# A change to a kernel

A Trainium2 kernel in raw Bass. Each change is traced through the code before it is run; then its result is given, and at the end why.

## The inputs

From the reference program:

~~~python
kernel_name = 'mk_flamingo_gated_d4_seqx_r8_942a25'
~~~

The reference program's inputs, by name, type and shape:

~~~text
x: float32 [32, 128, 128]
ctx_1024: float32 [32, 128, 128]
mask_BxSxS2_if1: int32 [32, 128, 128]
mask_1x1xSxS2_bf1: bool [1, 1, 128, 128]
g_xattn: float32 [4]
g_ffn: float32 [4]
L0_xattn_w_q: float32 [128, 128]
L0_xattn_w_k: float32 [128, 128]
L0_xattn_w_v: float32 [128, 128]
L0_xattn_w_o: float32 [128, 128]
L0_xattn_b_o: float32 [128]
L0_ffn_gate_w: float32 [8, 128]
L0_ffn_gate_bias: float32 [8]
L0_ffn_w1: float32 [8, 128, 128]
L0_ffn_w3: float32 [8, 128, 128]
L0_ffn_w2: float32 [8, 128, 128]
L0_ffn_sw1: float32 [256, 128]
L0_ffn_sw3: float32 [256, 128]
L0_ffn_sw2: float32 [128, 256]
L1_xattn_Wq: float32 [128, 128]
L1_xattn_bq: float32 [128]
L1_xattn_Wk: float32 [128, 128]
L1_xattn_bk: float32 [128]
L1_xattn_Wv: float32 [128, 128]
L1_xattn_bv: float32 [128]
L1_xattn_Wo: float32 [128, 128]
L1_xattn_bo: float32 [128]
L1_ffn_Wq: float32 [16, 64, 128]
L1_ffn_Wk: float32 [16, 64, 128]
L1_ffn_Wv: float32 [8, 64, 128]
L1_ffn_Ws: float32 [16, 8, 128]
L1_ffn_Wd: float32 [16, 8, 128]
L1_ffn_Wo: float32 [8, 128, 64]
L2_xattn_ig_kernel: float32 [384, 4]
L2_xattn_ig_bias: float32 [4]
L2_xattn_fg_kernel: float32 [384, 4]
L2_xattn_fg_bias: float32 [4]
L2_xattn_outnorm_weight: float32 [4, 32]
L2_ffn_w1: float32 [512, 128]
L2_ffn_conv_w: float32 [512, 1, 3]
L2_ffn_conv_b: float32 [512]
L2_ffn_w2: float32 [128, 512]
L3_xattn_Wq: float32 [128, 128]
L3_xattn_bq: float32 [128]
L3_xattn_Wk: float32 [128, 128]
L3_xattn_bk: float32 [128]
L3_xattn_Wv: float32 [128, 128]
L3_xattn_bv: float32 [128]
L3_xattn_Wo: float32 [128, 128]
L3_xattn_bo: float32 [128]
L3_xattn_W1: float32 [128, 512]
L3_xattn_b1: float32 [512]
L3_xattn_W2: float32 [512, 128]
L3_xattn_b2: float32 [128]
L3_xattn_ln1_g: float32 [128]
L3_xattn_ln1_b: float32 [128]
L3_xattn_ln2_g: float32 [128]
L3_xattn_ln2_b: float32 [128]
L3_ffn_gate_w: float32 [16, 128]
L3_ffn_bias_e: float32 [16]
L3_ffn_up_w: float32 [16, 64, 128]
L3_ffn_down_w: float32 [16, 128, 64]
L3_ffn_shared_up: float32 [256, 128]
L3_ffn_shared_down: float32 [128, 256]
~~~

## The kernel

This version passes the check below. Parts that the changes do not touch are left out, as marked.

~~~python
import itertools
from contextlib import ExitStack
import numpy as np
import concourse.bass as bass
from concourse import mybir
F32 = mybir.dt.float32
BF16 = mybir.dt.bfloat16
I32 = mybir.dt.int32
U8 = mybir.dt.uint8
ALU = mybir.AluOpType
ACT = mybir.ActivationFunctionType
AX = mybir.AxisListType
B, S, D = 32, 128, 128
G = 2
LANES = 2
TURNS = B // (G * LANES)
T = G * S
H, DH = 16, 8
HQ = 4
NEG = -1.0e30
LN_EPS = 1e-5
E0, F0 = 8, 2
# ... lines 23 to 26 left out
TG = S // 16
E3, I3 = 16, 64
ROUND = 1.5 * 2.0 ** 23
A0, M0, A1, SW, ML, CF, WA, M3 = range(8)
TURN, SHIFT = 39873, 1339
BEATS_PE = (
# ... lines 33 to 43 left out
BEATS_ACT = (
# ... lines 45 to 51 left out
BEATS_DVE = (
# ... lines 53 to 62 left out
BEATS_POOL = (
    56292, 62108, 65236, 78903, 83359, 84939, 84939, 88197, 90116, 92203, 92980,)
BEATS_SP = (
    -178284, -178284, -178193, -178193, -177326, -177326, -177326, -177009, -177009, -176487, -175517, -168289, -168289,
    -167984, -167955, -167955, -167775, -166618, -166580, -166580, -160674, -145843,)
SPARES = (
# ... lines 69 to 74 left out
Y_A0, Y_M0, Y_A1, Y_SW, Y_CF, Y_WA, Y_WF, Y_M3 = range(8)
# ... lines 76 to 91 left out
    def __init__(self, sems, per):
        self.sems, self.per = sems, per
    def __getitem__(self, k):
        return self.sems[k]
    def n(self, i, j=0):
        return i * self.per + j + 1
class Ticks:
    def __init__(self, sems):
        self.sems, self.n = sems, [0] * len(sems)
    def __getitem__(self, k):
        return self.sems[k]
    def up(self, k):
        self.n[k] += 1
        return self.sems[k]
# ... lines 106 to 117 left out
    at, cols = 0, {}
    for name, n in sizes.items():
        cols[name] = (at, n)
        at += n
    return cols, at
COLS, NCOLS = weight_columns()
ROWS_STEPS = 9
BIAS_ROWS = dict(bo0=(0, 0), bv1=(0, 128), bo1=(0, 256), bv3=(0, 384), bo3=(32, 0), fb2_3=(32, 128), convb=(64, 0))
def b3(ap, n=G):
    return ap.rearrange("p (b c) -> p b c", b=n)
def bc(ap, axis, n):
    a = ap.unsqueeze(axis)
    shape = list(a.shape)
    shape[axis] = n
    return a.broadcast_to(shape)
def cols(n, width=128):
    return slice(n * width, (n + 1) * width)
def build(nc, x_in, ctx_in, ctxT_in, mask0_in, mask1_in, w_in, pick_in, out):
    with ExitStack() as ctx:
        def sb(name, cols, dt=F32, parts=128):
            return ctx.enter_context(nc.sbuf_tensor(name, [parts, cols], dt))
        def pair(name, cols, dt=F32):
            return [sb(f"{name}_{k}", cols, dt) for k in range(LANES)]
        def sem(name):
            return ctx.enter_context(nc.semaphore(name))
        def signal(name, per):
            return Signal([sem(f"{name}_{k}") for k in range(LANES)], per)
        s_w0, s_w1, s_w2 = sem("w0_loaded"), sem("w1_loaded"), sem("w2_loaded")
        s_setup, s_gates, s_rows = sem("setup"), sem("gates"), sem("rows")
        s_wsum, s_wtot, s_wscale, s_quant = sem("wsum"), sem("wtot"), sem("wscale"), sem("quant")
        ctx_ld, x_ld, out_st = signal("ctx_ld", 48), signal("x_ld", 16), signal("out_st", 16)
        x_up = signal("x_up", 8)
        ve, pw = signal("ve", 11), signal("pw", 11)
        xn_ok, xnT_ps, xnT_ok = signal("xn_ok", 9), signal("xnT_ps", 12), signal("xnT_ok", 12)
        y_ps = signal("y_ps", 8)
        k_ps, k_ok, v_ps, v_ok, q_ps, q_ok = (signal(n, 3) for n in ("k_ps", "k_ok", "v_ps", "v_ok", "q_ps", "q_ok"))
        s_ps, nm_ok, p_ok = signal("s_ps", 25), signal("nm_ok", 25), signal("p_ok", 25)
        pT_ps, pT_ok, o_ps = signal("pT_ps", 25), signal("pT_ok", 25), signal("o_ps", 25)
        ov_ok, ot_ps, o_ok = signal("ov_ok", 4), signal("ot_ps", 4), signal("o_ok", 5)
        lg_ps, lg_ok, sg_ok = signal("lg_ps", 4), signal("lg_ok", 2), signal("sg_ok", 5)
        ac_ps, th_ok, h_ok = signal("ac_ps", 22), signal("th_ok", 12), signal("h_ok", 20)
        gp_ok, gT_ps, gT_ok = signal("gp_ok", 2), signal("gT_ps", 2), signal("gT_ok", 2)
        wd_ps, hw_ok = signal("wd_ps", 16), signal("hw_ok", 16)
        tile_ps, tile_ok = signal("tile_ps", 22), signal("tile_ok", 22)
        mx_ok, oa_ok = signal("mx_ok", 3), signal("oa_ok", 8)
        mx_st, sc_ld, dx_ok = signal("mx_st", 48), signal("sc_ld", 16), signal("dx_ok", 3)
        pv_st, pv_ld, mc_ld = ([signal(f"{n}{b}", 16) for b in range(G)] for n in ("pv_st", "pv_ld", "mc_ld"))
        vm_ps, vm_ok, ut_ps, ut_ok = (signal(n, 2) for n in ("vm_ps", "vm_ok", "ut_ps", "ut_ok"))
        vm_ld, o_ld = ([signal(f"{n}{b}", 16) for b in range(G)] for n in ("vm_ld", "o_ld"))
        vm_st, o_st = signal("vm_st", 32), signal("o_st", 64)
        dg_ok, a_ps, an_ok, d_ok = signal("dg_ok", 2), signal("a_ps", 3), signal("an_ok", 3), signal("d_ok", 3)
        c_ps, c_ok, cT_ps, cT_ok = signal("c_ps", 2), signal("c_ok", 4), signal("cT_ps", 4), signal("cT_ok", 4)
        h_ps = signal("h_ps", 1)
        vt, at, = Ticks([sem(f"dve_step_{k}") for k in range(LANES)]), Ticks([sem(f"act_step_{k}") for k in range(LANES)])
        banks = [ctx.enter_context(nc.psum_tensor(f"banks{i}", [128, 1024], F32)) for i in range(4)]
        wt = sb("w_sb", NCOLS)
        def w(name, a=0, b=None):
            start, n = COLS[name]
            return wt[:, start + a:start + (n if b is None else b)]
        m1_ld = sb("m1_ld", 128, U8)
        identb, ones, causb = sb("identb", 128, BF16), sb("ones", 128), sb("causb", 128, BF16)
        mb1 = sb("mb1", 128, BF16)
        onesb, rowsb = sb("onesb", 128, BF16), sb("rowsb", 512, BF16, 67)
        tg = sb("tg", 8)
        half = sb("half", 8)
        bq1s = sb("bq1s", 2)
# ... lines 184 to 186 left out
        ident = w("ident")
        pick0b = sb("pick0b", E0, BF16)
        pick3b = sb("pick3b", E3 // 2 * 128, BF16, 3 * E3)
        qk = pair("qk", 2 * 8 * T)
        gpart = pair("gpart", G * 128, BF16)
        gateT = pair("gateT", T, BF16)
# ... lines 193 to 199 left out
        P, PT = [p[:, 0:1024] for p in PP], [p[:, 1024:2048] for p in PP]
# ... lines 201 to 205 left out
        def scratch(name, *shape):
            return [nc.dram_tensor(f"{name}_{k}", (G, S) + shape, F32).ap() for k in range(LANES)]
# ... lines 208 to 224 left out
        def bank(k, n):
            return banks[2 * k + n // 2][:, cols(n % 2, 512)]
        def add_bias(pe, acc, name, in_group=False):
            row, col = BIAS_ROWS[name]
            n = acc.shape[1]
            return pe.matmul(acc, onesb[row:row + 3, :], rowsb[row:row + 3, col:col + n], start=False, stop=True,
                             skip_group_check=in_group)
        spares = [itertools.cycle(SPARES) for _ in range(LANES)]
        def spare(pe, k, n, c=0):
            for _ in range(next(spares[k])):
                pe.matmul(bank(k, n)[:, cols(c, T)], identb[:, :], bc(identb[:, :], 1, G), start=True, stop=True,
                          skip_group_check=True)
        def pe_turn(pe, k, i, j, src, n):
            spare(pe, k, n)
            pe.wait_ge(xn_ok[k], xn_ok.n(i, j))
            for b in range(G):
                e = pe.transpose(bank(k, n)[:, cols(b)], src[:, cols(b)], ident)
            e.then_inc(xnT_ps[k], 1)
        def pe_small_attention(pe, k, i, s):
            stage = (A0, A1)[s]
            wq, wk, wv, wo = (w(n + str(s)) for n in ("wq", "wk", "wv", "wo"))
            yield
            spare(pe, k, 3)
            if s == 0:
                pe.wait_ge(ctx_ld[k], 48 * (i + 1))
            if i + s:
                pe.wait_ge(x_up[k], x_up.n(i, stage - 1))
            pe.matmul(bank(k, 0)[:, 0:T], wk, ctxT[k][:, :], start=True, stop=True).then_inc(k_ps[k], 1)
            for b in range(G):
                o = bank(k, 1)[:, cols(b)]
                e = pe.matmul(o, ctxT[k][:, cols(b)], wv, start=True, stop=s == 0)
                if s == 1:
                    e = add_bias(pe, o, "bv1")
            e.then_inc(v_ps[k], 1)
            yield
            pe_turn(pe, k, i, (XN_A0, XN_A1)[s], xn[k], 2)
            yield
            spare(pe, k, 3)
            pe.wait_ge(xnT_ok[k], xnT_ok.n(i, (XT_A0, XT_A1)[s]))
            pe.matmul(bank(k, 3)[:, 0:T], wq, xnT[k][:, :], start=True, stop=True).then_inc(q_ps[k], 1)
            km = qk[k][:, 0:G * 512].rearrange("p (b n) -> p b n", b=G)
            v4 = va[k][:, 0:G * H * 32].rearrange("p (b h d) -> p b h d", b=G, h=H)
            mask = [mb0[k][:, cols(b)] if s == 0 else mb1[:, :] for b in range(G)]
            def scores(p):
                b, first = p // 2, 2 * (p % 2)
# ... lines 270 to 274 left out
                for c in range(2):
                    if p:
                        pe.wait_ge(p_ok[k], p_ok.n(i, 8 * s + 2 * p - 2 + c))
                    pe.matmul(bank(k, c), identb[:, :], bc(mask[b], 1, HQ), start=True, stop=False, skip_group_check=True)
                for c in range(2):
                    rows = cols(first + c, 32)
                    pe.matmul(bank(k, c), qT[k][rows, cols(b)], km[rows, b, :], start=False, stop=True,
                              skip_group_check=True).then_inc(s_ps[k], 1)
            def values(u):
                b, g = divmod(u, 4)
                if u == 4:
                    pe.wait_ge(ov_ok[k], ov_ok.n(i, 2 * s))
                if g < 3:
                    spare(pe, k, 3, 1)
                pe.wait_ge(pT_ok[k], pT_ok.n(i, 8 * s + u))
                for j in range(HQ):
                    e = pe.matmul(bank(k, 3)[32 * j:32 * j + 32, cols(g)], v4[:, b, HQ * g + j, :],
                                  PT[k][:, 512 * (u % 2) + 128 * j:][:, 0:128], start=True, stop=True,
                                  tile_position=(0, 32 * j))
                e.then_inc(o_ps[k], 1)
            def turn_out(b):
                n = 2 * b
                spare(pe, k, n)
                pe.wait_ge(ov_ok[k], ov_ok.n(i, 2 * s + b))
                for g in range(4):
                    e = pe.transpose(bank(k, n)[:, cols(g)], oTu[k][:, cols(g)], ident)
                e.then_inc(ot_ps[k], 1)
# ... lines 302 to 328 left out
            for b in range(G):
                o = bank(k, 1)[:, cols(b)]
                pe.matmul(o, oT[k][:, cols(b)], wo, start=True, stop=False)
                e = add_bias(pe, o, ("bo0", "bo1")[s])
            e.then_inc(y_ps[k], 1)
        def pe_turn_map(pe, k, i, first, u):
            if u >= 1:
                pe.wait_ge(pT_ok[k], pT_ok.n(i, first + u - 1))
            spare(pe, k, 2)
            pe.wait_ge(p_ok[k], p_ok.n(i, first + u))
            for j in range(HQ):
                e = pe.transpose(bank(k, 2)[:, cols(j)], P[k][:, 512 * (u % 2) + 128 * j:][:, 0:128], ident)
            e.then_inc(pT_ps[k], 1)
        def pe_mixture0(pe, k, i):
            yield
            pe_turn(pe, k, i, XN_M0, xn[k], 0)
            if i == 0 and k == 0:
                pe.wait_ge(s_wsum, 2)
                pe.matmul(bank(k, 3)[:, 0:2], ones[:, :], wstat[:, 2:4], start=True, stop=True).then_inc(s_wtot, 1)
# ... lines 348 to 350 left out
            for b in range(G):
                e = pe.matmul(bank(k, 1)[:, cols(b, E0)], xnT[k][:, cols(b)], w("gw0"), start=True, stop=True)
            e.then_inc(lg_ps[k], 1)
            for n in range(E0 + F0):
                yield
                if n == 0 and i == 0 and k == 0:
                    pe.wait_ge(s_wscale, 1)
                if n == 3:
                    pe.wait_ge(lg_ok[k], lg_ok.n(i))
                if n >= 4:
                    pe.wait_ge(h_ok[k], h_ok.n(i, n - 4))
                hb = bank(k, (2, 3, 0, 1)[n % 4])
                pe.matmul(hb[:, 0:T], w("w1_0", n * 128, (n + 1) * 128), xnT[k][:, :], start=True, stop=True)
                pe.matmul(hb[:, T:2 * T], w("w3_0", n * 128, (n + 1) * 128), xnT[k][:, :], start=True,
                          stop=True).then_inc(ac_ps[k], 1)
            yield
            pe.wait_ge(h_ok[k], h_ok.n(i, 8))
            spare(pe, k, 2)
            pe_turn_gates(pe, k, i, 0)
            yield from pe_weighed_sum(pe, k, i, 0, [pick0b[0:3 * E0, n:n + 1].broadcast_to((3 * E0, 128)) for n in range(E0)],
                                      3 * E0, "w2_0")
        def pe_turn_gates(pe, k, i, s):
            pe.wait_ge(gp_ok[k], gp_ok.n(i, s))
            bb = bank(k, 2)[:, 0:T // 2].bitcast(BF16)
            for b in range(G):
                e = pe.transpose(bb[:, cols(b)], gpart[k][:, cols(b)], identb[:, :])
            e.then_inc(gT_ps[k], 1)
        def pe_weighed_sum(pe, k, i, s, sel, rows, weight):
            def widen(n):
                if n == 0:
                    spare(pe, k, 1)
                    pe.wait_ge(gT_ok[k], gT_ok.n(i, s))
                if n >= 3:
                    pe.wait_ge(hw_ok[k], hw_ok.n(i, 8 * s + n - 3))
                pe.matmul(bank(k, (1, 3, 2)[n % 3])[:, 0:T], sel[n], gateT[k][0:rows, :], start=True,
                          stop=True).then_inc(wd_ps[k], 1)
            def add(n):
                if n < 8:
                    pe.wait_ge(hw_ok[k], hw_ok.n(i, 8 * s + n))
                for b in range(G):
                    e = pe.matmul(bank(k, 0)[:, cols(b)], qk[k][:, n * T + b * 128:n * T + (b + 1) * 128],
                                  w(weight, n * 128, (n + 1) * 128), start=n == 8 and b == 0, stop=n == 7, skip_group_check=True)
                return e
            yield
            pe.wait_ge(h_ok[k], h_ok.n(i, 10 * s + 9))
            add(8)
            add(9)
            for n in range(11):
                if n < 8:
                    yield
                    widen(n)
                if n >= 3:
                    yield
                    e = add(n - 3)
            e.then_inc(y_ps[k], 1)
        def pe_switched_attention(pe, k, i):
            qA, kA = qk[k][:, 0:8 * T], qk[k][:, 8 * T:16 * T]
            yield
            if i == 0:
# ... lines 410 to 485 left out
            def project_out(b):
                spare(pe, k, 2, 1)
                pe.wait_ge(ut_ok[k], ut_ok.n(i, b))
                uT = tmp[k][:, cols(b, 512)].rearrange("p (e q) -> p e q", e=E1)
                for n in range(E1):
                    for half in range(2):
                        rows = cols(half, 64)
                        e = pe.matmul(bank(k, 2)[rows, cols(b)], uT[rows, n, :], w("so1", n * 128, (n + 1) * 128)[rows, :],
                                      start=n == 0, stop=n == E1 - 1, skip_group_check=True, tile_position=(64 * half, 64 * half))
                return e
# ... lines 496 to 519 left out
            yield
            project_out(1).then_inc(y_ps[k], 1)
        def pe_mlstm(pe, k, i):
            NGK = 2 * NH2
            v4 = va[k][:, 0:G * NH2 * (DH2 + 1)].rearrange("p (b h d) -> p b h d", b=G, h=NH2)
            lg = [bank(k, 1)[:, cols(b, NGK)] for b in range(G)]
            def maps(s):
                for b in range(G):
                    for j in range(2):
                        rows = cols(2 * s + j, 32)
                        e = pe.matmul(bank(k, 2 + j)[:, cols(2 * s + b)], xnT[k][rows, cols(b)], ctxT[k][rows, cols(b)],
                                      start=True, stop=True, skip_group_check=True)
                e.then_inc(c_ps[k], 1)
# ... lines 533 to 553 left out
            for s in range(2):
# ... lines 555 to 558 left out
                pe.matmul(bank(k, s), ones[:, :], tmp[k][:, cols(s, 512)], start=False, stop=True,
                          skip_group_check=True).then_inc(a_ps[k], 1)
            for s in range(2):
                yield
# ... lines 563 to 579 left out
        def pe_conv_ffn(pe, k, i):
            yield
            pe_turn(pe, k, i, XN_CF, xn[k], 0)
            for s in range(3):
# ... lines 584 to 594 left out
                if s >= 1:
# ... lines 596 to 606 left out
                    for n in range(4):
                        e = pe.matmul(bank(k, 0)[:, cols(b)], r2T[k][:, b * F2 + n * 128:b * F2 + (n + 1) * 128],
                                      w2b[:, cols(n)], start=n == 0, stop=n == 3)
            e.then_inc(y_ps[k], 1)
        def pe_wide_attention(pe, k, i):
            qA, kA = qk[k][:, 0:T], qk[k][:, 8 * T:9 * T]
            v3 = va[k][:, 0:G * (D + 1)].rearrange("p (b d) -> p b d", b=G)
            yield
            spare(pe, k, 3)
            pe.wait_ge(x_up[k], x_up.n(i, CF))
            pe.matmul(bank(k, 0)[:, 0:T], w("wk3"), ctxT[k][:, :], start=True, stop=True).then_inc(k_ps[k], 1)
            for b in range(G):
# ... lines 619 to 658 left out
            for b in range(G):
                o = bank(k, 0)[:, cols(b)]
                pe.matmul(o, oT[k][:, cols(b)], w("wo3"), start=True, stop=False)
                e = add_bias(pe, o, "bo3")
            e.then_inc(y_ps[k], 1)
            yield
            pe_turn(pe, k, i, XN_WA2, xn[k], 2)
# ... lines 666 to 680 left out
            for b in range(G):
                e = add_bias(pe, bank(k, 0)[:, cols(b)], "fb2_3", True)
            e.then_inc(y_ps[k], 1)
        def pe_mixture3(pe, k, i):
            yield
# ... lines 686 to 692 left out
            for n in range(10):
# ... lines 694 to 696 left out
                if n >= 4:
                    pe.wait_ge(h_ok[k], h_ok.n(i, 10 + n - 4))
                pe.matmul(bank(k, (2, 3, 0, 1)[n % 4])[:, 0:T], w("up3", n * 128, (n + 1) * 128), xnT[k][:, :], start=True,
                          stop=True).then_inc(ac_ps[k], 1)
            yield
            pe.wait_ge(h_ok[k], h_ok.n(i, 16))
            spare(pe, k, 0)
            pe.wait_ge(h_ok[k], h_ok.n(i, 18))
            pe_turn_gates(pe, k, i, 1)
            yield from pe_weighed_sum(pe, k, i, 1, [pick3b[:, cols(n)] for n in range(8)], 3 * E3, "down3")
        def pe_lane(pe, k):
            for i in range(TURNS):
                yield from pe_small_attention(pe, k, i, 0)
                yield from pe_mixture0(pe, k, i)
                yield from pe_small_attention(pe, k, i, 1)
                yield from pe_switched_attention(pe, k, i)
                yield from pe_mlstm(pe, k, i)
                yield from pe_conv_ffn(pe, k, i)
                yield from pe_wide_attention(pe, k, i)
                yield from pe_mixture3(pe, k, i)
        def act_turned(act, k, i, j, n):
            act.wait_ge(xnT_ps[k], xnT_ps.n(i, j))
            act.activation(xnT[k][:, :], bank(k, n)[:, 0:T], ACT.Copy).then_inc(xnT_ok[k], 1)
        def act_map(act, k, i, n, u, bank_, maps):
            act.wait_ge(nm_ok[k], nm_ok.n(i, n))
            if u >= 2:
                act.wait_ge(pT_ps[k], pT_ps.n(i, n - 2))
            for j in range(maps):
                m = 4 * (u % 4) + j
                e = act.activation(P[k][:, 512 * (u % 2) + 128 * j:][:, 0:128], bank_[:, cols(j)], ACT.Exp, bias=nm[k][:, m:m + 1])
            e.then_inc(p_ok[k], 1)
        def act_map_turned(act, k, i, n, u, maps):
            act.wait_ge(pT_ps[k], pT_ps.n(i, n))
            if u >= 2:
                act.wait_ge(o_ps[k], o_ps.n(i, n - 2))
            act.activation(PT[k][:, 512 * (u % 2):512 * (u % 2) + maps * 128], bank(k, 2)[:, 0:maps * 128],
                           ACT.Copy).then_inc(pT_ok[k], 1)
        def act_small_attention(act, k, i, s):
# ... lines 735 to 738 left out
            for j in range(HQ):
                e = act.activation(km[:, :, j, :], b3(bank(k, 0)[:, 0:T]), ACT.Identity, scale=w("head4", j, j + 1),
                                   bias=0.0 if s == 0 else bkm[:, j:j + 1])
            e.then_inc(k_ok[k], 1)
            yield
# ... lines 744 to 746 left out
            act.activation(qT[k], bank(k, 3)[:, 0:T], ACT.Identity, scale=DH ** -0.5,
                           bias=0.0 if s == 0 else bq1s[:, 0:1]).then_inc(q_ok[k], 1)
            def gather_out(b):
                act.wait_ge(o_ps[k], o_ps.n(i, 8 * s + 4 * b + 3))
                act.activation(oTu[k], bank(k, 3), ACT.Copy).then_inc(ov_ok[k], 1)
# ... lines 752 to 760 left out
            gather_out(1)
            yield
            act.wait_ge(xnT_ps[k], xnT_ps.n(i, (XT_O0, XT_O1)[s]))
            act.activation(oT[k][:, :], bank(k, 0)[:, 0:T], ACT.Copy).then_inc(xnT_ok[k], 1)
        def act_mixture0(act, k, i):
            sc = gs[k][:, 0:G * E0]
            yield
            act_turned(act, k, i, XT_M0, 0)
            for n in range(E0 + F0):
                if n == 1:
                    yield
                    act.wait_ge(lg_ok[k], lg_ok.n(i))
                    act.activation(sc, sc, ACT.Exp).then_inc(sg_ok[k], 1)
                yield
                act.wait_ge(ac_ps[k], ac_ps.n(i, n))
                act.activation(th[k][n % 4][:, 0:T], bank(k, (2, 3, 0, 1)[n % 4])[:, 0:T], ACT.Tanh,
                               scale=0.5).then_inc(th_ok[k], 1)
            yield
            act_gates_turned(act, k, i, 0, 3 * E0)
        def act_gates_turned(act, k, i, s, rows):
            act.wait_ge(gT_ps[k], gT_ps.n(i, s))
            act.activation(gateT[k][0:rows, :], bank(k, 2)[:, 0:T // 2].bitcast(BF16)[0:rows, :], ACT.Copy).then_inc(gT_ok[k], 1)
        def act_switched_attention(act, k, i):
            qA, kA = qk[k][:, 0:8 * T], qk[k][:, 8 * T:16 * T]
            yield
            act_turned(act, k, i, XT_SW, 0)
            yield
            act.wait_ge(lg_ps[k], lg_ps.n(i, 1))
            act.activation(gs[k][:, :].rearrange("p (s b c) -> p b s c", s=2, b=G),
                           bank(k, 1)[:, :].rearrange("p (b s c) -> p b s c", s=2, b=G), ACT.Copy).then_inc(sg_ok[k], 1)
            for b in range(G):
                yield
                act.wait_ge(tile_ps[k], tile_ps.n(i, 0 + b))
                act.activation(pv1[k][:, cols(b, 512)], bank(k, 2 + b), ACT.Copy, scale=0.5).then_inc(tile_ok[k], 1)
            act.wait_ge(sg_ok[k], sg_ok.n(i, 1))
            act.activation(gt[k][:, 0:256], gs[k][:, 0:256], ACT.Tanh, scale=0.5).then_inc(sg_ok[k], 1)
            for n in range(16):
                yield
                act.wait_ge(tile_ps[k], tile_ps.n(i, 2 + n))
                act.activation((qA, kA)[n % 2][:, cols(n // 2, T)], bank(k, n % 4)[:, 0:T], ACT.Copy,
                               scale=(D1 ** -0.5, 1.0)[n % 2]).then_inc(tile_ok[k], 1)
            def spread(dense, blocks, mask, width):
                d3 = dense.rearrange("p (n c) -> p n c", c=width)
                b3_ = blocks.rearrange("p (n c) -> p n c", c=4 * width)
                for t in range(4):
                    e = act.activation(b3_[:, :, cols(t, width)], d3, ACT.Copy, scale=w(mask, t, t + 1))
                e.then_inc(dx_ok[k], 1)
            def keep_values(b):
                act.wait_ge(vm_ps[k], vm_ps.n(i, b))
                act.activation(vr[k][b].rearrange("p (g f d) -> p f g d", g=TG, f=2),
                               banks[2 * k + 1][:, :].rearrange("p (f g d) -> p f g d", f=2, g=TG), ACT.Copy).then_inc(vm_ok[k], 1)
            def keep_outputs(b):
                act.wait_ge(ut_ps[k], ut_ps.n(i, b))
                for r in range(2):
                    dst = tmp[k][:, cols(b, 512)].rearrange("p (e g r q) -> p g r q e", e=E1, g=TG, r=2)[:, :, r]
                    e = act.activation(dst, bank(k, r)[:, cols(b, 256)].rearrange("p (g q e) -> p g q e", g=TG, e=E1), ACT.Copy)
                e.then_inc(ut_ok[k], 1)
# ... lines 818 to 917 left out
        def act_mixture3(act, k, i):
# ... lines 919 to 923 left out
            for n in range(10):
# ... lines 925 to 928 left out
                act.wait_ge(at[k], at.n[k])
                act.activation(h, h, ACT.Square).then_inc(h_ok[k], 1)
            yield
            act_gates_turned(act, k, i, 1, 3 * E3)
        def act_lane(act, k):
            for i in range(TURNS):
                yield from act_small_attention(act, k, i, 0)
                yield from act_mixture0(act, k, i)
                yield from act_small_attention(act, k, i, 1)
                yield from act_switched_attention(act, k, i)
                yield from act_mlstm(act, k, i)
                yield from act_conv_ffn(act, k, i)
                yield from act_wide_attention(act, k, i)
                yield from act_mixture3(act, k, i)
        def dve_rstd(dve, k, i, j, a, mul, add):
            dve.wait_ge(vt[k], vt.n[k])
            dve.tensor_scalar(a, a, mul, add, ALU.mult, ALU.add).then_inc(ve[k], 1)
            yield
            dve.wait_ge(pw[k], pw.n(i, j))
# ... lines 948 to 960 left out
        def dve_scaled_norm(dve, k, i, j, a, gain, shift, sig):
# ... lines 962 to 977 left out
            e.then_inc(sig, 1)
        def dve_gated_add(dve, k, i, stage, y, n):
            dve.wait_ge(y_ps[k], y_ps.n(i, y))
            layer = stage // 2 + 4 * (stage % 2)
            dve.scalar_tensor_tensor(x[i % 2][k][:, :], bank(k, n)[:, 0:T], tg[:, layer:layer + 1], x[i % 2][k][:, :],
                                     ALU.mult, ALU.add).then_inc(x_up[k], 1)
        def dve_top(dve, k, src, width, reps, mask, work1, work2, rev):
            n = src.shape[1] // width
# ... lines 986 to 1011 left out
        def dve_rank(dve, k, src, width, mask, pairs, below, above, tri, limit):
            n = src.shape[1] // width
            src3, mask3 = (a.rearrange("p (n e) -> p n e", e=width) for a in (src, mask))
            lo, hi = (a[:, 0:n * width].rearrange("p (n e) -> p n e", e=width) for a in (below, above))
            p4 = pairs[:, 0:n * width * width].rearrange("p (n i j) -> p n i j", i=width, j=width)
            p3 = pairs[:, 0:n * width * width].rearrange("p (n c) -> p n c", n=n)
            dve.wait_ge(vt[k], vt.n[k])
            dve.tensor_tensor(p4, bc(src3, 2, width), bc(src3, 3, width), ALU.is_ge).then_inc(vt.up(k), 1)
            dve.wait_ge(vt[k], vt.n[k])
            dve.tensor_tensor(p3, p3, bc(tri, 1, n), ALU.mult).then_inc(vt.up(k), 1)
            yield
            dve.wait_ge(vt[k], vt.n[k])
            dve.tensor_reduce(hi, p4.rearrange("p n i j -> p n j i"), AX.X, ALU.add).then_inc(vt.up(k), 1)
            dve.tensor_reduce(lo, p4, AX.X, ALU.add).then_inc(vt.up(k), 1)
            yield
            dve.wait_ge(vt[k], vt.n[k] - 1)
            dve.tensor_tensor(hi, hi, bc(limit, 1, n), ALU.add).then_inc(vt.up(k), 1)
            dve.wait_ge(vt[k], vt.n[k])
            dve.tensor_tensor(mask3, lo, hi, ALU.is_lt).then_inc(vt.up(k), 1)
            yield
        def dve_max(dve, k, i, n, first, scores, maps, clamp):
            m = nm[k][:, first:first + maps]
            dve.wait_ge(s_ps[k], s_ps.n(i, n))
            e = dve.tensor_reduce(m, b3(scores[:, 0:maps * 128], maps), AX.X, ALU.max, negate=True)
            if clamp:
                e.then_inc(vt.up(k), 1)
                dve.wait_ge(vt[k], vt.n[k])
                e = dve.tensor_scalar(m, m, -NEG / 10, None, ALU.min)
            e.then_inc(nm_ok[k], 1)
        def dve_small_attention(dve, k, i, s):
# ... lines 1042 to 1044 left out
            if s == 0:
# ... lines 1046 to 1049 left out
                if i:
                    dve.wait_ge(x_up[k], x_up.n(i - 1, M3))
                dve.tensor_scalar(mb0[k][:, :], m_ld[k][:, :], 0.0, NEG, ALU.is_equal, ALU.mult)
            else:
                dve.wait_ge(x_up[k], x_up.n(i, stage - 1))
            next(ln)
            v4 = va[k][:, 0:G * H * 32].rearrange("p (b h d) -> p b h d", b=G, h=H)
# ... lines 1057 to 1084 left out
        def dve_small_out(dve, k, i, s, b):
            rec = sm[k][:, cols(b, H)]
            o3 = bank(k, 2 * b).rearrange("p (h d) -> p h d", h=H)
            dve.wait_ge(ot_ps[k], ot_ps.n(i, 2 * s + b))
            dve.reciprocal(rec, o3[:, :, DH]).then_inc(vt.up(k), 1)
            dve.wait_ge(vt[k], vt.n[k])
            dve.tensor_tensor(oa[k][:, cols(b)].rearrange("p (h d) -> p h d", h=H), o3[:, :, 0:DH], bc(rec, 2, DH),
                              ALU.mult).then_inc(o_ok[k], 1)
        def dve_mixture0(dve, k, i):
            ne = G * E0
            sc, sel = gs[k][:, 0:ne], gs[k][:, ne:2 * ne]
            sc3, sel3 = b3(sc), b3(sel)
            mx = sm[k][:, 0:G]
            yield
            dve.wait_ge(x_up[k], x_up.n(i, A0))
            ln = dve_layernorm(dve, k, i, VE_M0, x[i % 2][k], xn[k], xn_ok[k])
            next(ln)
            if i == 0 and k == 0:
                dve_weight_sums(dve)
            yield
            next(ln, None)
            def hidden(n):
                a, c = (bank(k, (2, 3, 0, 1)[n % 4])[:, cols(m, T)] for m in range(2))
                tn = th[k][n % 4][:, 0:T]
                dve.wait_ge(th_ok[k], th_ok.n(i, n))
                dve.scalar_tensor_tensor(tn, tn, 1.0, a, ALU.add, ALU.mult).then_inc(vt.up(k), 1)
                dve.wait_ge(vt[k], vt.n[k])
                dve.scalar_tensor_tensor(qk[k][:, cols(n, T)], tn, 0.5 if n >= E0 else 1.0, c, ALU.mult,
                                         ALU.mult).then_inc(h_ok[k], 1)
            def gates():
                l3 = b3(bank(k, 1)[:, 0:ne])
                dve.wait_ge(lg_ps[k], lg_ps.n(i, 0))
                dve.tensor_reduce(mx, l3, AX.X, ALU.max).then_inc(vt.up(k), 1)
                dve.wait_ge(vt[k], vt.n[k])
                dve.tensor_tensor(sc3, l3, bc(mx, 2, E0), ALU.subtract).then_inc(lg_ok[k], 1)
                yield
                dve.wait_ge(sg_ok[k], sg_ok.n(i, 0))
                dve.tensor_reduce(mx, sc3, AX.X, ALU.add).then_inc(vt.up(k), 1)
                dve.wait_ge(vt[k], vt.n[k])
                dve.reciprocal(mx, mx).then_inc(vt.up(k), 1)
                yield
                dve.wait_ge(vt[k], vt.n[k])
                dve.tensor_tensor(sc3, sc3, bc(mx, 2, E0), ALU.mult).then_inc(vt.up(k), 1)
                dve.wait_ge(vt[k], vt.n[k])
                dve.tensor_tensor(sel3, sc3, bc(w("gb0"), 1, G), ALU.add).then_inc(vt.up(k), 1)
                yield from dve_rank(dve, k, sel, E0, gm[k][:, 0:ne], gw1[k], gw2[k], gw2[k][:, 16:], w("tri8"), w("lim8"))
                dve.wait_ge(vt[k], vt.n[k])
                dve.scalar_tensor_tensor(sc, sc, 0.5, gm[k][:, 0:ne], ALU.mult, ALU.mult).then_inc(vt.up(k), 1)
                yield from dve_split_gates(dve, k, sc, E0)
            g = gates()
            yield
            next(g)
            if i == 0 and k == 0:
                dve_quantise(dve)
            for n in range(E0 + F0):
                yield
                hidden(n)
                yield
                next(g, None)
            for _ in g:
                pass
            for n in range(E0):
                yield
                dve_weigh(dve, k, i, 0, n)
            yield
            dve_gated_add(dve, k, i, M0, Y_M0, 0)
        def dve_split_gates(dve, k, src, width):
            parts = gpart[k][:, :].rearrange("p (b c) -> p b c", b=G)[:, :, 0:3 * width].rearrange("p b (m e) -> p b m e", m=3)
            s3 = b3(src)
            for m in range(3):
                dve.wait_ge(vt[k], vt.n[k])
                e = dve.tensor_copy(parts[:, :, m, :], s3)
                if m == 2:
                    e.then_inc(gp_ok[k], 1)
                else:
                    e.then_inc(vt.up(k), 1)
                    dve.wait_ge(vt[k], vt.n[k])
                    dve.tensor_tensor(s3, s3, parts[:, :, m, :], ALU.subtract).then_inc(vt.up(k), 1)
                yield
        def dve_weigh(dve, k, i, s, n):
            h = qk[k][:, cols(n, T)]
            dve.wait_ge(wd_ps[k], wd_ps.n(i, 8 * s + n))
            if s == 1:
                dve.wait_ge(h_ok[k], h_ok.n(i, 10 + n))
            dve.tensor_tensor(h, h, bank(k, (1, 3, 2)[n % 3])[:, 0:T], ALU.mult).then_inc(hw_ok[k], 1)
        def dve_switched_attention(dve, k, i):
            yield
            dve.wait_ge(x_up[k], x_up.n(i, A1))
            ln = dve_layernorm(dve, k, i, VE_SW, x[i % 2][k], xn[k], xn_ok[k])
            next(ln)
# ... lines 1175 to 1193 left out
            def chosen():
                yield from dve_top(dve, k, gs[k][:, 256:512], E1, 2, gm[k][:, 256:512], seld[k][:, 0:256], seld[k][:, 256:512],
                                   w("rev8"))
                dve.wait_ge(vt[k], vt.n[k])
                dve.memset(tp[k][:, 63:64], 0.0).then_inc(mx_ok[k], 1)
            c = chosen()
            def divide(u):
                b, g = divmod(u, 4)
                o4 = bank(k, 3).rearrange("p (h s d) -> p h s d", h=HQ, s=2)
                rec = sm[k][:, cols(u % 4, HQ)]
                dst = oa[k][:, :].rearrange("p (b g j r d) -> p b g j r d", b=G, g=2, j=HQ, r=2)[:, b, g // 2, :, g % 2, :]
                dve.wait_ge(o_ps[k], o_ps.n(i, 16 + u))
                dve.reciprocal(rec, o4[:, :, 1, 0]).then_inc(vt.up(k), 1)
                dve.wait_ge(vt[k], vt.n[k])
                dve.tensor_tensor(dst, o4[:, :, 0, :], bc(rec, 2, D1), ALU.mult).then_inc(oa_ok[k], 1)
# ... lines 1209 to 1224 left out
        def dve_mlstm(dve, k, i):
# ... lines 1226 to 1232 left out
            yield
            dve.wait_ge(x_up[k], x_up.n(i, SW))
            ln = dve_layernorm(dve, k, i, VE_ML, x[i % 2][k], xn[k], xn_ok[k])
            next(ln)
# ... lines 1237 to 1299 left out
            dve.wait_ge(vt[k], vt.n[k])
            dve.tensor_tensor(xc, xc, hc, ALU.add).then_inc(x_up[k], 1)
        def dve_conv_ffn(dve, k, i):
            x3, xx = b3(xn[k][:, :]), b3(x[i % 2][k][:, :])
            h2 = oa[k][:, 0:G * F2]
            am, sc = sm[k][:, 0:G], sm[k][:, G:2 * G]
            yield
            dve.wait_ge(x_up[k], x_up.n(i, ML))
            ln = dve_layernorm(dve, k, i, VE_CF, x[i % 2][k], xn[k], vt[k])
            next(ln)
# ... lines 1310 to 1317 left out
            dve.wait_ge(vt[k], vt.n[k])
            dve.reciprocal(sc, am).then_inc(vt.up(k), 1)
            dve.wait_ge(vt[k], vt.n[k])
            for b in range(G):
                dve.tensor_scalar(x3[:, b, :], x3[:, b, :], sc[:, b:b + 1], ROUND, ALU.mult, ALU.add).then_inc(vt.up(k), 1)
            yield
            dve.wait_ge(vt[k], vt.n[k])
# ... lines 1325 to 1349 left out
            yield
            dve.wait_ge(y_ps[k], y_ps.n(i, Y_CF))
            dve.wait_ge(c_ok[k], c_ok.n(i, 3))
            for b in range(G):
                e = dve.scalar_tensor_tensor(xx[:, b, :], bank(k, 0)[:, cols(b)], scales[:, 2 * G + b:2 * G + b + 1], xx[:, b, :],
                                             ALU.mult, ALU.add)
            e.then_inc(x_up[k], 1)
        def dve_wide_attention(dve, k, i):
            v3 = va[k][:, 0:G * (D + 1)].rearrange("p (b d) -> p b d", b=G)
            yield
            dve.wait_ge(x_up[k], x_up.n(i, CF))
            ln = dve_layernorm(dve, k, i, VE_WA, x[i % 2][k], xn[k], xn_ok[k])
            next(ln)
# ... lines 1363 to 1381 left out
            yield
            dve.wait_ge(y_ps[k], y_ps.n(i, Y_WA))
            dve.tensor_tensor(xn[k][:, :], xn[k][:, :], bank(k, 0)[:, 0:T], ALU.add).then_inc(vt.up(k), 1)
            dve.wait_ge(vt[k], vt.n[k])
            yield from dve_scaled_norm(dve, k, i, VE_WA2, xn[k], w("g1_3"), w("b1_3"), xn_ok[k])
            yield
            dve.wait_ge(y_ps[k], y_ps.n(i, Y_WF))
            dve.tensor_tensor(xn[k][:, :], xn[k][:, :], bank(k, 0)[:, 0:T], ALU.add).then_inc(vt.up(k), 1)
            dve.wait_ge(vt[k], vt.n[k])
            yield from dve_scaled_norm(dve, k, i, VE_WA3, xn[k], w("g2_3"), w("b2_3"), vt[k])
            vt.up(k)
            dve.wait_ge(vt[k], vt.n[k])
            dve.scalar_tensor_tensor(x[i % 2][k][:, :], xn[k][:, :], tg[:, 3:4], x[i % 2][k][:, :], ALU.mult, ALU.add).then_inc(x_up[k], 1)
        def dve_mixture3(dve, k, i):
            ne, ng = G * E3, G * 4
# ... lines 1397 to 1399 left out
            yield
            dve.wait_ge(x_up[k], x_up.n(i, WA))
            ln = dve_layernorm(dve, k, i, VE_M3, x[i % 2][k], xn[k], xn_ok[k])
            next(ln)
# ... lines 1404 to 1406 left out
            dve.wait_ge(sg_ok[k], sg_ok.n(i, 4))
            dve.tensor_scalar(sc, sc, 1.0, None, ALU.add).then_inc(vt.up(k), 1)
            dve.wait_ge(vt[k], vt.n[k])
            dve.reciprocal(sc, sc).then_inc(vt.up(k), 1)
            dve.wait_ge(vt[k], vt.n[k])
            dve.tensor_tensor(sel3, sc3, bc(w("gb3"), 1, G), ALU.add).then_inc(vt.up(k), 1)
            def routing():
# ... lines 1414 to 1422 left out
                dve.wait_ge(vt[k], vt.n[k])
                dve.tensor_tensor(sc, sc, mk, ALU.mult).then_inc(vt.up(k), 1)
                dve.wait_ge(vt[k], vt.n[k])
                dve.tensor_reduce(tot, sc3, AX.X, ALU.add).then_inc(vt.up(k), 1)
# ... lines 1427 to 1445 left out
            yield
            dve.wait_ge(y_ps[k], y_ps.n(i, Y_M3))
            if i:
                dve.wait_ge(out_st[k], 16 * i)
            dve.scalar_tensor_tensor(y_st[k], bank(k, 0)[:, 0:T], tg[:, 7:8], x[i % 2][k][:, :], ALU.mult, ALU.add).then_inc(x_up[k], 1)
        def dve_setup(dve):
            dve.memset(ones[:, :], 1.0)
            dve.memset(onesb[:, :], 1.0)
            dve.memset(half[:, :], -0.5)
            for k in range(LANES):
                dve.memset(gpart[k][:, :], 0.0)
                dve.memset(va3[k][:, G * H, :], 1.0)
            dve.wait_ge(s_w0, 16)
            dve.tensor_copy(identb[:, :], ident).then_inc(s_setup, 1)
# ... lines 1460 to 1488 left out
        def dve_weight_sums(dve):
            dve.wait_ge(s_w2, 16)
            dve.tensor_scalar(bq1s[:, 1:2], w("bq3"), D ** -0.5, None, ALU.mult)
            dve.tensor_scalar(nwt[:, :], w("nw2"), tg[:, 2:3], -DH2 ** 0.5, ALU.mult, ALU.mult)
            for n, name in enumerate(("cw1", "cw2")):
                dve.tensor_reduce(wstat[:, 2 + n:3 + n], w(name), AX.X, ALU.add, apply_absolute_value=True).then_inc(s_wsum, 1)
# ... lines 1495 to 1514 left out
        def dve_lane(dve, k):
            for i in range(TURNS):
                yield from dve_small_attention(dve, k, i, 0)
                yield from dve_mixture0(dve, k, i)
                yield from dve_small_attention(dve, k, i, 1)
                yield from dve_switched_attention(dve, k, i)
                yield from dve_mlstm(dve, k, i)
                yield from dve_conv_ffn(dve, k, i)
                yield from dve_wide_attention(dve, k, i)
                yield from dve_mixture3(dve, k, i)
        def pool_lane(pool, k):
            for i in range(TURNS):
                for j in range(11):
                    yield
                    if j == VE_HN:
                        a = sm[k][:, 24:24 + G * NH2]
                    else:
                        a = mv[k][:, :].rearrange("p (b c) -> p b c", c=2)[:, :, 1]
                    n = a.shape[-1]
                    pool.wait_ge(ve[k], ve.n(i, j))
                    pool.tensor_tensor(a, a, half[:, 0:n], ALU.pow).then_inc(pw[k], 1)
        block = ctx.enter_context(nc.Block())
        @block.tensor
        def _(pe):
            pe.wait_ge(s_setup, 1)
            weave(BEATS_PE, (pe_lane(pe, 0), pe_lane(pe, 1)))
        @block.scalar
        def _(act):
            act.wait_ge(s_w0, 16)
            act.activation(tg[:, :], w("gates"), ACT.Tanh).then_inc(s_gates, 1)
            weave(BEATS_ACT, (act_lane(act, 0), act_lane(act, 1)))
        @block.vector
        def _(dve):
            dve_setup(dve)
            weave(BEATS_DVE, (dve_lane(dve, 0), dve_lane(dve, 1)))
        @block.gpsimd
        def _(pool):
            weave(BEATS_POOL, (pool_lane(pool, 0), pool_lane(pool, 1)))
        @block.sync
        def _(sp):
            def load_ctx(k, i):
                n = (i * LANES + k) * G
                for dst, src in ((ctxN[k], ctx_in), (m_ld[k], mask0_in)):
                    sp.dma_start(b3(dst[:, :]), src[n:n + G, :, :].rearrange("b t c -> t b c")).then_inc(ctx_ld[k], 16)
                sp.dma_start(ctxT[k][:, :], ctxT_in[:, n * S:(n + G) * S]).then_inc(ctx_ld[k], 16)
            def load_x(k, i):
                n = (i * LANES + k) * G
                sp.dma_start(b3(x[i % 2][k][:, :]), x_in[n:n + G, :, :].rearrange("b t c -> t b c")).then_inc(x_ld[k], 16)
            def sp_lane(k):
                for i in range(TURNS):
# ... lines 1565 to 1604 left out
                    yield
                    sp.wait_ge(x_up[k], x_up.n(i, WA))
                    if i + 1 < TURNS:
                        load_x(k, i + 1)
                        load_ctx(k, i + 1)
                    yield
                    sp.wait_ge(x_up[k], x_up.n(i, M3))
                    n = (i * LANES + k) * G
                    sp.dma_start(out[n:n + G, :, :].rearrange("b t c -> t b c"), b3(y_st[k])).then_inc(out_st[k], 16)
# ... lines 1614 to 1626 left out
def pack_weights(v):
    def row(a):
        return np.broadcast_to(np.asarray(a).reshape(1, -1), (128, np.asarray(a).size))
    def col(a):
        a = np.asarray(a)
        return a.reshape(-1, 128).T
    def tiles(a):
        a = np.asarray(a)
        return a.reshape(-1, 128, a.shape[1]).transpose(1, 0, 2).reshape(128, -1)
    p = np.arange(128)
    f = {k: np.asarray(a) for k, a in v.items()}
    parts = dict(
# ... lines 1639 to 1648 left out
        pick0=np.tile(np.eye(E0, dtype=np.float32), (128 // E0, 1)),
# ... lines 1650 to 1654 left out
        w2_0=tiles(np.concatenate([f["L0_ffn_w2"].transpose(0, 2, 1).reshape(-1, D), f["L0_ffn_sw2"].T])),
# ... lines 1656 to 1660 left out
        so1=np.tile(f["L1_ffn_Wo"].transpose(2, 0, 1).reshape(D1, -1), (2, 1)),
# ... lines 1662 to 1686 left out
def kernel(**inputs):
# ... lines 1688 to 1691 left out
    arrays = {
# ... lines 1693 to 1698 left out
        "pick": np.tile(np.repeat(np.eye(E3, dtype=np.float32), 64, axis=1), (3, 1)),
    }
    arrays = {k: np.ascontiguousarray(a) for k, a in arrays.items()}
    args = [nc.dram_tensor(k, a.shape, mybir.dt.from_np(a.dtype), kind="ExternalInput").ap() for k, a in arrays.items()]
    out = nc.dram_tensor("out", (B, S, D), F32, kind="ExternalOutput").ap()
# ... lines 1704 to 1707 left out
~~~

## The check

Each version is built for the chip and then run in the instruction-level simulator with its race detector on. The run must end, and the outputs must be finite and agree with the reference within bounds. A version can fail by a data race, a semaphore race, a deadlock, NaN or inf, wrong values, a read of memory that it has not written, or a refusal by the build. The simulator fills memory that was never written with NaN and refuses most reads of bytes that still belong to an earlier tile.

## Change 1, to the kernel above

~~~diff
--- before.py
+++ after.py
@@ -156,8 +156,8 @@
         ov_ok, ot_ps, o_ok = signal("ov_ok", 4), signal("ot_ps", 4), signal("o_ok", 5)
         lg_ps, lg_ok, sg_ok = signal("lg_ps", 4), signal("lg_ok", 2), signal("sg_ok", 5)
         ac_ps, th_ok, h_ok = signal("ac_ps", 22), signal("th_ok", 12), signal("h_ok", 20)
-        gp_ok, gT_ps, gT_ok = signal("gp_ok", 2), signal("gT_ps", 2), signal("gT_ok", 2)
-        wd_ps, hw_ok = signal("wd_ps", 16), signal("hw_ok", 16)
+        gp_ok, gT_ps, gT_ok = signal("gp_ok", 1), signal("gT_ps", 1), signal("gT_ok", 1)
+        wd_ps, hw_ok = signal("wd_ps", 16), signal("hw_ok", 15)
         tile_ps, tile_ok = signal("tile_ps", 22), signal("tile_ok", 22)
         mx_ok, oa_ok = signal("mx_ok", 3), signal("oa_ok", 8)
         mx_st, sc_ld, dx_ok = signal("mx_st", 48), signal("sc_ld", 16), signal("dx_ok", 3)
@@ -366,11 +366,32 @@
             yield
             pe.wait_ge(h_ok[k], h_ok.n(i, 8))
             spare(pe, k, 2)
-            pe_turn_gates(pe, k, i, 0)
-            yield from pe_weighed_sum(pe, k, i, 0, [pick0b[0:3 * E0, n:n + 1].broadcast_to((3 * E0, 128)) for n in range(E0)],
-                                      3 * E0, "w2_0")
+            def shared():
+                pe.wait_ge(h_ok[k], h_ok.n(i, 9))
+                for n in (8, 9):
+                    for b in range(G):
+                        e = pe.matmul(bank(k, 0)[:, cols(b)], qk[k][:, n * T + b * 128:n * T + (b + 1) * 128],
+                                      w("w2_0", n * 128, (n + 1) * 128), start=n == 8 and b == 0, stop=n == 9, skip_group_check=True)
+                e.then_inc(y_ps[k], 1)
+            def expert(n):
+                if n == 0:
+                    spare(pe, k, 1)
+                if n >= 3:
+                    pe.wait_ge(hw_ok[k], hw_ok.n(i, n - 3))
+                for b in range(G):
+                    e = pe.matmul(bank(k, (1, 3, 2)[n % 3])[:, cols(b)], qk[k][:, n * T + b * 128:n * T + (b + 1) * 128],
+                                  w("w2_0", n * 128, (n + 1) * 128), start=True, stop=True)
+                e.then_inc(wd_ps[k], 1)
+            yield
+            shared()
+            for n in range(11):
+                if n < 8:
+                    yield
+                    expert(n)
+                if n >= 3:
+                    yield
         def pe_turn_gates(pe, k, i, s):
-            pe.wait_ge(gp_ok[k], gp_ok.n(i, s))
+            pe.wait_ge(gp_ok[k], gp_ok.n(i))
             bb = bank(k, 2)[:, 0:T // 2].bitcast(BF16)
             for b in range(G):
                 e = pe.transpose(bb[:, cols(b)], gpart[k][:, cols(b)], identb[:, :])
@@ -379,14 +400,14 @@
             def widen(n):
                 if n == 0:
                     spare(pe, k, 1)
-                    pe.wait_ge(gT_ok[k], gT_ok.n(i, s))
+                    pe.wait_ge(gT_ok[k], gT_ok.n(i))
                 if n >= 3:
-                    pe.wait_ge(hw_ok[k], hw_ok.n(i, 8 * s + n - 3))
+                    pe.wait_ge(hw_ok[k], hw_ok.n(i, 7 + n - 3))
                 pe.matmul(bank(k, (1, 3, 2)[n % 3])[:, 0:T], sel[n], gateT[k][0:rows, :], start=True,
                           stop=True).then_inc(wd_ps[k], 1)
             def add(n):
                 if n < 8:
-                    pe.wait_ge(hw_ok[k], hw_ok.n(i, 8 * s + n))
+                    pe.wait_ge(hw_ok[k], hw_ok.n(i, 7 + n))
                 for b in range(G):
                     e = pe.matmul(bank(k, 0)[:, cols(b)], qk[k][:, n * T + b * 128:n * T + (b + 1) * 128],
                                   w(weight, n * 128, (n + 1) * 128), start=n == 8 and b == 0, stop=n == 7, skip_group_check=True)
@@ -776,9 +797,8 @@
                 act.activation(th[k][n % 4][:, 0:T], bank(k, (2, 3, 0, 1)[n % 4])[:, 0:T], ACT.Tanh,
                                scale=0.5).then_inc(th_ok[k], 1)
             yield
-            act_gates_turned(act, k, i, 0, 3 * E0)
         def act_gates_turned(act, k, i, s, rows):
-            act.wait_ge(gT_ps[k], gT_ps.n(i, s))
+            act.wait_ge(gT_ps[k], gT_ps.n(i))
             act.activation(gateT[k][0:rows, :], bank(k, 2)[:, 0:T // 2].bitcast(BF16)[0:rows, :], ACT.Copy).then_inc(gT_ok[k], 1)
         def act_switched_attention(act, k, i):
             qA, kA = qk[k][:, 0:8 * T], qk[k][:, 8 * T:16 * T]
@@ -1130,7 +1150,9 @@
                 yield from dve_rank(dve, k, sel, E0, gm[k][:, 0:ne], gw1[k], gw2[k], gw2[k][:, 16:], w("tri8"), w("lim8"))
                 dve.wait_ge(vt[k], vt.n[k])
                 dve.scalar_tensor_tensor(sc, sc, 0.5, gm[k][:, 0:ne], ALU.mult, ALU.mult).then_inc(vt.up(k), 1)
-                yield from dve_split_gates(dve, k, sc, E0)
+                yield
+                dve.wait_ge(vt[k], vt.n[k])
+                dve.tensor_scalar(sc, sc, tg[:, 4:5], None, ALU.mult).then_inc(vt.up(k), 1)
             g = gates()
             yield
             next(g)
@@ -1143,11 +1165,28 @@
                 next(g, None)
             for _ in g:
                 pass
+            xk = x[i % 2][k]
             for n in range(E0):
                 yield
-                dve_weigh(dve, k, i, 0, n)
-            yield
-            dve_gated_add(dve, k, i, M0, Y_M0, 0)
+                if n == 0:
+                    dve.wait_ge(y_ps[k], y_ps.n(i, Y_M0))
+                    dve.scalar_tensor_tensor(xk[:, :], bank(k, 0)[:, 0:T], tg[:, 4:5], xk[:, :], ALU.mult,
+                                             ALU.add).then_inc(vt.up(k), 1)
+                dve.wait_ge(wd_ps[k], wd_ps.n(i, n))
+                for b in range(G):
+                    if n and b:
+                        dve.wait_ge(hw_ok[k], hw_ok.n(i, n - 1))
+                    else:
+                        dve.wait_ge(vt[k], vt.n[k] - b)
+                    e = dve.scalar_tensor_tensor(xk[:, cols(b)], bank(k, (1, 3, 2)[n % 3])[:, cols(b)], sc[:, b * E0 + n:b * E0 + n + 1],
+                                                 xk[:, cols(b)], ALU.mult, ALU.add)
+                    if b == 0:
+                        e.then_inc(vt.up(k), 1)
+                    elif n < E0 - 1:
+                        e.then_inc(hw_ok[k], 1)
+                    else:
+                        e.then_inc(x_up[k], 1)
+            yield
         def dve_split_gates(dve, k, src, width):
             parts = gpart[k][:, :].rearrange("p (b c) -> p b c", b=G)[:, :, 0:3 * width].rearrange("p b (m e) -> p b m e", m=3)
             s3 = b3(src)
~~~

### Trace

1. The hunks, in order.
   - Signals: `gp_ok`, `gT_ps`, `gT_ok` go from 2 to 1 per turn, and `hw_ok` from 16 to 15.
   - `pe_mixture0`: the gate transposes and weighed sum go. `shared()` puts chunks 8 and 9 in bank 0, and `expert(n)` puts each unweighted product in bank 1, 3 or 2.
   - `pe_turn_gates`, `pe_weighed_sum`, `act_gates_turned`: indices follow the new counts. The ACT call for mixture 0 goes.
   - `gates()`: the split becomes a multiply of `sc` by `tg[:, 4:5]`.
   - `dve_mixture0`: `x` accumulates the shared part and eight gated products. `vt`, `hw_ok` and `x_up` are incremented.

2. Do the signal counts match the increments?
   - `hw_ok`: the new loop increments at `elif n < E0 - 1`, so n=0..6, seven times. `dve_weigh` with s=1 adds eight, total 15.
   - At turn 0 expert 0 gives 1 and expert 6 gives 7. Mixture 3 gives 8 to 15, and `hw_ok.n(i, 7 + n)` asks 8 for n=0 and 15 for n=7. `7 + n - 3` for n=3 asks 8, the first weighing, which read the same bank. At turn 1 expert 3 asks 16, the first new increment.
   - `wd_ps` keeps eight plus eight. `gp_ok`, `gT_ps`, `gT_ok` each get one increment, from mixture 3, and wait for i+1.
   - `y_ps` still gets one from mixture 0. `x_up` gets one, from n=7, b=1.
   The counts agree.

3. Is the sum the same?
   - The old code multiplied hidden chunk n, [128 hidden, 256 tokens], by the widened gate, then multiplied by `w2_0` chunk n. The new matmul takes `qk[... n*T + b*128 ...]` as lhsT, so its output is [token, D], and token is the partition. The gate for a token is `sc[:, b*E0+n]`, which is `b3(sc)`'s layout: b=1, n=7 is column 15, the last of 16.
   - Expert chunks carry factor 1.0 and the gate 0.5; shared chunks carry 0.5. Both are kept.
   - The layer index of M0=1 is 0 + 4*1 = 4, so `tg[:, 4:5]` is the right gate. It multiplies the shared part once and `sc` once.
   Arithmetic is equivalent, up to rounding.

4. Does the accumulate flag in bank 0 lose anything? `start` is true only for n=8, b=0. That clears the bank's bits; n=8, b=1 then overwrites columns 128-255 whose bits are clear, and n=9 adds to both. The Trainium skill's PSUM page gives just this idiom for two groups with disjoint columns. In `expert`, both b have `start=True`, but each is one matmul, and nothing accumulates later, so clearing b=0's bits leaves its data intact.

5. Are banks free when PE writes them?
   - `shared()` waits `h_ok.n(i, 9)`; DVE has then finished hidden chunks 0..9, whose reads follow ACT's Tanh by `th_ok`. Banks 2, 3, 0, 1 are free. The gate logits in bank 1 were released by `lg_ok` before hidden n=3.
   - `spare(pe, k, 1)` in expert 0 follows that wait. The earlier spare in bank 2 follows `h_ok.n(i, 8)`, the last user of bank 2.
   - Experts 0, 1, 2 take banks 1, 3, 2. Expert 3 returns to bank 1 after `hw_ok` 0, incremented by b=1 of n=0; b=0 is earlier on the same FIFO engine. Expert 7 takes bank 3 after `hw_ok` 4, the previous reader of bank 3.
   - The next stage's K product writes bank 0 after `x_up.n(i, M0)`, the end of the last read. V in bank 1, the turn in bank 2 and Q in bank 3 follow it in PE's queue.
   No PSUM overlap remains.

6. Are the read-modify-writes of `x` ordered on DVE? Same-engine reads after writes need waits, so let N be `vt` after hidden chunk 9, issued later than the multiply of `sc`.
   - The shared step reads `x`, last written before the `x_up.n(i, A0)` wait, and increments to N+1.
   - n=0, b=0 waits N+1, covering `sc` and `x`, and increments to N+2. n=0, b=1 waits `vt.n - 1` = N+1, the same facts, and increments `hw_ok`.
   - n=1, b=0 waits N+2: columns 0-127 from n=0. b=1 waits `hw_ok.n(i, 0)`: columns 128-255 from n=0.
   - n=4, b=0 waits N+5, the write of n=3; b=1 waits `hw_ok` 3. n=7, b=0 waits N+8; b=1 waits `hw_ok` 6, then increments `x_up`.
   Does `x_up` cover n=7, b=0? The VectorE queue is strict FIFO and its ops complete through one pipeline; the increment sits on the later op. The conv stage's final addition uses the same shape, one increment on the last b. Both halves are covered.

7. Does `sc` survive, and is it complete? `for _ in g: pass` exhausts the generator before the expert slots. The multiply has `dve.wait_ge(vt[k], vt.n[k])` before it. ACT's next printed write that names `gs` is in switched attention, after `lg_ps.n(i, 1)`, downstream of later `x_up` values. Left-out lines of small attention cannot be judged.

8. What did the removed gate transposes order?
   - `gpart` and `gateT` now serve mixture 3 only. `gpart` is zeroed in `dve_setup`, so the full-width transpose reads written bytes; its next writer is one turn later. `gateT[0:48]` is written by ACT before `gT_ok`.
   - `qk` chunk 7 is read by expert 7; the next writer, ACT's `km`, waits `k_ps`, incremented by a later matmul. MATMULs complete in program order.
   These close.

9. Could the fixed interleave deadlock?
   - PE yields: the yield before `shared()` matches the one before `add(8)`, and the 11-trip loop yields at the same places. ACT keeps its yield. DVE keeps eight plus one; yields in `g` are consumed inside. `weave` is left out, but lane yield counts do not change.
   - DVE slot 0 newly waits `y_ps`, whose producer precedes expert 0, already needed in that slot. Expert 3 waits `hw_ok` 0, whose DVE slot is where `dve_weigh` 0 stood. The chain through ACT is only removed, and `x_up` is issued earlier.
   No new backward edge arises.

10. Operands: `scalar_tensor_tensor` has one PSUM tensor, an SBUF fp32 [128,1] scalar and SBUF in/out, all starting at partition 0. It has one PSUM input, as required. The `tg` scalar was already used in stage A0. Legal.

11. Weighing: no fault follows from the printed lines. The riskiest new access is the chained in-place update of `x` columns 128-255, closed by `dve.wait_ge(hw_ok[k], hw_ok.n(i, n - 1))`, with `x_up` on the last one. Some risk remains in left-out lines that might use the recounted signals. The forecast is a pass.

Verdict before the run: it passes the check (chance of passing: 90 in 100).

### Result

The version failed with a data race.

~~~text
PsumBankConflict: PSUM bank conflict (core 0): DVE READ(banks1) and the earlier PE WRITE(banks1) both use PSUM bank 3, partitions 0-31, and nothing orders them: the earlier instruction is PE instruction #301 and engine DVE is only synchronized with PE instructions through #297.
Prior Instruction I-465 :  PE Matmult out=[dt.float32@banks1_set+512:[[1024, 128], [1, 256]]] in=[dt.bfloat16@identb_set:[[128, 128], [0, 2], [1, 128]], dt.bfloat16@identb_set:[[128, 128], [1, 128]]] start_tensor_calc=True stop_tensor_calc=True tile_size=(128, 128) tile_position=(0, 0) 
Current Instruction I-22456 : DVE TensorScalarPtr wait:S[dve_step_0]>=50 out=[dt.float32@x0_0_set:[[256, 128], [1, 128]]] in=[dt.float32@banks1_set+512:[[1024, 128], [1, 128]], dt.float32@gs_0_set+7:[[512, 128], [1, 1]], dt.float32@x0_0_set:[[256, 128], [1, 128]]] op0=AluOpType.mult reverse0=False op1=AluOpType.add reverse1=False apply_transpose=False is_tensor_scalar_addr=False is_scalar_tensor_tensor=True is_tensor_tensor_scan=False negate_second_output=False  update:S[dve_step_0]++1
~~~

## Trying a fix

The message sets a PE write of bank 3, `identb` times `identb` into `banks1` at 512, against DVE's read with scalar `gs_0_set+7`: lane 0, expert 7, b=0. Its `dve_step_0>=50` orders DVE with itself only. PE #301 is a `spare`, likely the one opening `pe_small_attention` for s=1, issued before its `x_up` wait. Trace step 5 starts that stage at K and misses it. Formerly `add(7)` waited for `hw_ok` 7 first; the new loop's bare `yield` dropped that. PE's last wait is now expert 7's `hw_ok` 4, leaving banks 2, 1 and 3, experts 5 to 7, unread. The repair needs a free bank: bank 0, whose shared read precedes `hw_ok` 0. Waiting earlier also works, but idles the spares. For s=0, bank 3 stays: mixture 3 still waits for `hw_ok`.

~~~diff
--- before.py
+++ after.py
@@ -245,5 +245,5 @@
             wq, wk, wv, wo = (w(n + str(s)) for n in ("wq", "wk", "wv", "wo"))
             yield
-            spare(pe, k, 3)
+            spare(pe, k, (3, 0)[s])
             if s == 0:
                 pe.wait_ge(ctx_ld[k], 48 * (i + 1))
~~~

For s=1 the spares now write bank 0. DVE's shared read of it ended before n=0, b=1 could raise `hw_ok`, which expert 3 awaited, so the write is ordered. K overwrites bank 0 with `start=True` after `x_up`. No count or yield moves. The remaining risk is a second fault behind the first: left-out lines of the next stage, or the `x_up` increment covering both halves of `x`, a shape the conv stage already uses. Chance of passing: 85 in 100.

The patched version passed the check.

The run confirms that the opening spare of the s=1 stage was the conflicting write; it was not run on a chip. The patch cures the fault with no wait added, and gives up nothing of the change. That "Waiting earlier also works" was not run; the other place to mend is the `x_up` wait, moved above that spare for s=1.

## Why change 1 failed

Two engines on one PSUM bank and quadrant must be ordered, by the Trainium skill's PSUM page: on a chip an overlap raises `PSUM_COLLISION` and mostly gives wrong reads. A spare that finishes first would replace expert 7's product (not run). Before the change, `add(7)` kept PE behind DVE's multiply by the last widened gate, so the next stage's filler could not overtake that read.

The trace in hindsight. Step 5 went wrong. It said "The next stage's K product writes bank 0 after `x_up.n(i, M0)`" and concluded "No PSUM overlap remains", taking the K product for PE's first write of the next stage. Reading `pe_small_attention` from its first line would have shown the spare before both waits. Step 5 had checked the spares inside the mixture, but not this one.

Step 8 asked what the removed gate transposes ordered. It never listed the wait removed with `add(7)`.

Step 8 also named `km` as the next writer of `qk` chunk 7. In the printed PE lines `km` is `qk[k][:, 0:G * 512]`, columns 0 to 1023, so it covers chunks 0 to 3 only; chunk 7 is columns 1792 to 2047. Step 11 rested on step 5: it said that no fault follows from the printed lines, and it ranked the wrong access as the riskiest.

To carry over. When a consumer moves from PE's next matmul to DVE, list the waits PE loses and follow PE's queue past the stage's end, filler matmuls included, up to a wait that covers DVE's last read; on that stretch PE must not write a PSUM bank and quadrant whose earlier DVE read is not ordered before the write.
